# A change to a kernel

A Trainium2 kernel in raw Bass. Each change is traced through the code before it is run; then its result is given, and at the end why.

## The inputs

From the reference program:

~~~python
kernel_name = 'mk_hybrid_d2_jaxref_r8_a6b881'
~~~

The reference program's inputs, by name, type and shape:

~~~text
L0_attn_a_x: float32 [2, 1024, 128]
L0_attn_a_Wq: float32 [128, 128]
L0_attn_a_bq: float32 [128]
L0_attn_a_Wk: float32 [128, 128]
L0_attn_a_bk: float32 [128]
L0_attn_a_Wv: float32 [128, 128]
L0_attn_a_bv: float32 [128]
L0_attn_a_Wo: float32 [128, 128]
L0_attn_a_bo: float32 [128]
L0_attn_b_wqk: float32 [128, 128]
L0_attn_b_wov: float32 [128, 128]
L0_ffn_gate_w: float32 [8, 128]
L0_ffn_w1: float32 [8, 128, 128]
L0_ffn_b1: float32 [8, 128]
L0_ffn_w2: float32 [8, 128, 128]
L0_ffn_b2: float32 [8, 128]
L0_ffn_w3: float32 [8, 128, 128]
L0_ffn_b3: float32 [8, 128]
L0_ffn_sw1: float32 [256, 128]
L0_ffn_sw2: float32 [256, 128]
L0_ffn_sw3: float32 [128, 256]
L1_attn_a_Wq: float32 [128, 128]
L1_attn_a_bq: float32 [128]
L1_attn_a_Wk: float32 [128, 128]
L1_attn_a_bk: float32 [128]
L1_attn_a_Wv: float32 [128, 128]
L1_attn_a_bv: float32 [128]
L1_attn_a_Wo: float32 [128, 128]
L1_attn_a_bo: float32 [128]
L1_attn_a_pos_emb: float32 [1, 8, 125]
L1_attn_b_qA: float32 [4, 4, 4]
L1_attn_b_qS: float32 [4, 32, 32]
L1_attn_b_qb: float32 [128]
L1_attn_b_kA: float32 [4, 4, 4]
L1_attn_b_kS: float32 [4, 32, 32]
L1_attn_b_kb: float32 [128]
L1_attn_b_vA: float32 [4, 4, 4]
L1_attn_b_vS: float32 [4, 32, 32]
L1_attn_b_vb: float32 [128]
L1_attn_b_oA: float32 [4, 4, 4]
L1_attn_b_oS: float32 [4, 32, 32]
L1_attn_b_ob: float32 [128]
L1_attn_b_g1: float32 [128]
L1_attn_b_b1: float32 [128]
L1_attn_b_g2: float32 [128]
L1_attn_b_b2: float32 [128]
L1_ffn_Wqkv: float32 [6, 128, 3072]
L1_ffn_q_scale: float32 [6, 64]
L1_ffn_k_scale: float32 [6, 64]
L1_ffn_Wo: float32 [6, 1024, 128]
L1_ffn_ln_g: float32 [6, 128]
L1_ffn_ln_b: float32 [6, 128]
L1_ffn_W1: float32 [6, 128, 682]
L1_ffn_b1: float32 [6, 682]
L1_ffn_W2: float32 [6, 341, 128]
L1_ffn_b2: float32 [6, 128]
~~~

## The kernel

This version passes the check below. Parts that the changes do not touch are left out, as marked.

~~~python
from contextlib import ExitStack
import numpy as np
import concourse.bass as bass
from concourse import mybir
F32 = mybir.dt.float32
BF16 = mybir.dt.bfloat16
ALU = mybir.AluOpType
ACT = mybir.ActivationFunctionType
AX = mybir.AxisListType.X
P = 128
B, L, D = 2, 1024, 128
NT = B * L // P
# ... lines 13 to 17 left out
A_WIN, A_H, A_DH = 64, 16, 8
E_N, I_SH = 8, 256
H, DH = 16, 8
DEPTH, LH, LD, LW = 6, 16, 64, 32
# ... lines 22 to 29 left out
        self.engine, self.sem, self.n = engine, sem, 0
# ... lines 31 to 35 left out
def build(nc, t, out):
    ctx = ExitStack()
    with ctx:
        te, ve, ac, gp, sp = nc.tensor, nc.vector, nc.scalar, nc.gpsimd, nc.sync
# ... lines 40 to 50 left out
        PS = ctx.enter_context(nc.psum_tensor("PS", [P, 8, 512], F32))
        def flat(a, b):
            return PS[:, a:b, :].rearrange("p a b -> p (a b)")
        X = sb("X", P, NT, D)
# ... lines 55 to 64 left out
        wo = sb("l_wo", P, 2, LH // 2, D)
# ... lines 66 to 102 left out
        def load_attention(l, k):
# ... lines 104 to 106 left out
            else:
                half = slice((k - 12) * 4, (k - 11) * 4)
                sp.dma_start(wo[:, l % 2, half, :], t["l_wo"][l % DEPTH].rearrange("(c p) d -> p c d", p=P)[:, half, :]).then_inc(w_attn, 16)
# ... lines 110 to 154 left out
            load_ffn(0)
            sp.wait_ge(early_in, 16 * len(pairs))
        def norm_stats(g, src):
            par = g % 2
            for j in range(4):
                m = ve.bn_stats(stats[:, par, j, :], src[:, 4 * g + j, :])
            V.step(m)
            V.wait()
            for j in range(4):
                m = ve.bn_aggr(meanvar[:, par, j, :], stats[:, par, j, :])
            V.step(m)
            V.wait()
            ve.tensor_scalar(rstd[:, par, :], meanvar[:, par, :, 1], EPS, None, ALU.add).then_inc(var_out)
        def norm_root(g):
            gp.wait_ge(var_out, g + 1)
            gp.tensor_tensor(rstd[:, g % 2, :], rstd[:, g % 2, :], minus_half[:, 0:4], ALU.pow).then_inc(rstd_out)
        def norm_apply(g, src, xn, turned=True, affine=None):
            par = g % 2
            ve.wait_ge(rstd_out, g + 1)
            if turned and g >= 2:
                ve.wait_ge(turn_mm, g - 1)
            V.wait()
            for j in range(4):
                m = ve.tensor_scalar(xn[:, j, :], src[:, 4 * g + j, :], meanvar[:, par, j, 0:1], rstd[:, par, j:j + 1],
                                     ALU.subtract, ALU.mult)
            if affine is not None:
                gain, shift = affine
                V.step(m)
                V.wait()
                V.step(ve.tensor_tensor(xn, xn, over(gain[:, :], 1, [P, 4, D]), ALU.mult))
                V.wait()
                m = ve.tensor_tensor(xn, xn, over(shift[:, :], 1, [P, 4, D]), ALU.add)
            m.then_inc(xn_out)
        def norm_turn(g, xn):
            te.wait_ge(xn_out, g + 1)
            if g >= 2:
                te.wait_ge(xT_out, g - 1)
            for j in range(4):
                m = te.transpose(PS[:, 7 * (g % 2), j * P:(j + 1) * P], xn[:, j, :], ident[:, :])
            m.then_inc(turn_mm)
        def norm_copy(g, dst, reused=False):
            ac.wait_ge(turn_mm, g + 1)
            if reused and g >= 2:
                ac.wait_ge(xT_free, g - 1)
            ac.copy(dst, PS[:, 7 * (g % 2), :]).then_inc(xT_out)
        def kept_T(g):
            return XNT[:, A_WIN + 512 * g:A_WIN + 512 * (g + 1)]
        def begin():
            sp.dma_start(X[:, :, :], t["x"].rearrange("b (i p) d -> p (b i) d", p=P)).then_inc(loaded, 16)
            sp.dma_start(ident[:, :], t["ident"]).then_inc(loaded, 16)
            G.step(gp.memset(minus_half[:, :], -0.5))
            G.step(gp.memset(XNT[:, 0:A_WIN], 0.0))
            G.wait()
        qk_mm, v_mm, sc_mm, p_turn, pv_mm, o_turn, o_mm = signals("a_qk_mm a_v_mm a_sc_mm a_p_turn a_pv_mm a_o_turn a_o_mm")
        kT_out, qT_out, exp_out, pT_out, oT_out = signals("a_kT_out a_qT_out a_exp_out a_pT_out a_oT_out")
        km_out, vc_out, sub_out, o_out, add_out, bias_out = signals(
            "a_km_out a_vc_out a_sub_out a_o_out a_add_out a_bias_out")
        def window_attention():
            with ExitStack() as own:
                def sl(name, *shape):
                    return own.enter_context(nc.sbuf_tensor("a_" + name, list(shape), F32))
                W_K, VR = A_WIN + P, 4
                wq, wk, wv, wo = (sl(n, P, D) for n in ("wq", "wk", "wv", "wo"))
                bq, bk = sl("bq", P, 1), sl("bk", P, 1)
                bv, bo = sl("bv", P, D), sl("bo", P, D)
                headmask = sl("headmask", P, 4)
                qT = sl("qT", P, 2, P)
                kT = sl("kT", P, W_K)
                kTm = sl("kTm", P, 2, 4, W_K)
                vc = sl("vc", P, VR, 2, A_H, A_DH + 1)
                S = sl("S", P, 2, A_H, P)
                pT = sl("pT", P, 2, A_H, P)
                mx, rs = sl("mx", P, A_H), sl("rs", P, A_H)
                o, oT = sl("o", P, D), sl("oT", P, P)
                G.step(gp.memset(vc[:, :, :, :, :], 1.0))
                G.wait()
                for dst, src in ((wq[:, :], t["a_wqT"]), (wk[:, :], t["a_wkT"]), (wv[:, :], t["a_wvT"]), (wo[:, :], t["a_woT"]),
                                 (headmask[:, :], t["a_headmask"]), (bq[:, :], column("a_bq")), (bk[:, :], column("a_bk")),
                                 (bv[:, :], row("a_bv", D)), (bo[:, :], row("a_bo", D))):
                    sp.dma_start(dst, src).then_inc(loaded, 16)
                sp.wait_ge(loaded, 16 * 11)
                fence()
                load_early()
                def xw(i, a, b):
                    return XNT[:, i * P + a:i * P + b]
                def pe():
                    def project_v(i):
                        if i >= 1:
                            te.wait_ge(vc_out, i)
                        if i >= 3:
                            te.wait_ge(pT_out, 4 * (i - 3) + 3)
                        for c in range(2):
                            m = te.matmul(PS[:, 2, c * P:(c + 1) * P], xw(i, A_WIN * c, A_WIN * c + P), wv[:, :], start=True, stop=True)
                        m.then_inc(v_mm)
                    def project_qk(i):
                        if i >= 5:
                            te.wait_ge(oT_out, i - 4)
                        if i >= 1:
                            te.wait_ge(qT_out, i)
                        te.matmul(PS[:, 0, 0:P], wq[:, :], xw(i, A_WIN, W_K), start=True, stop=True)
                        te.matmul(PS[:, 0, P:P + W_K], wk[:, :], xw(i, 0, W_K), start=True, stop=True).then_inc(qk_mm)
                    def scores(i, k):
                        par = i % 2
                        te.wait_ge(qT_out, i + 1)
                        te.wait_ge(km_out, i + 1)
                        if i >= 1:
                            te.wait_ge(sub_out, 2 * (i - 1) + k + 1)
                        for c in range(2):
                            for g in (2 * k, 2 * k + 1):
                                rows = slice(32 * g, 32 * g + 32)
                                m = te.matmul(PS[A_WIN * c:A_WIN * (c + 1), 4 + g, :], qT[rows, par, A_WIN * c:A_WIN * (c + 1)],
                                              kTm[rows, par, :, A_WIN * c:A_WIN * c + P], start=True, stop=True)
                        m.then_inc(sc_mm)
                    def turn(i, n):
                        te.wait_ge(exp_out, 2 * i + n // 2 + 1)
                        if 4 * i + n >= 2:
                            te.wait_ge(pT_out, 4 * i + n - 1)
                        if n == 0:
                            te.wait_ge(vc_out, min(i + 3, NT))
                        if i >= 3 and n == 1:
                            te.wait_ge(add_out, i - 2)
                        for h in range(4):
                            m = te.transpose(PS[:, 2 + n % 2, h * P:(h + 1) * P], S[:, i % 2, 4 * n + h, :], ident[:, :])
                        m.then_inc(p_turn)
                    def values(i, n):
                        te.wait_ge(vc_out, i + 1)
                        te.wait_ge(pT_out, 4 * i + n + 1)
                        if i >= 1 and n == 0:
                            te.wait_ge(o_out, i)
                        for h in range(4 * n, 4 * n + 4):
                            for c in range(2):
                                m = te.matmul(PS[A_WIN * c:A_WIN * (c + 1), 1, h * (A_DH + 1):(h + 1) * (A_DH + 1)],
                                              pT[:, i % 2, h, A_WIN * c:A_WIN * (c + 1)], vc[:, i % VR, c, h, :],
                                              start=True, stop=True)
                        if n == 3:
                            m.then_inc(pv_mm)
                    def turn_o(i):
                        te.wait_ge(o_out, i + 1)
                        te.wait_ge(qT_out, min(i + 5, NT))
                        te.transpose(PS[:, 0, 0:P], o[:, :], ident[:, :]).then_inc(o_turn)
                    def output(i):
                        te.wait_ge(oT_out, i + 1)
                        te.wait_ge(pT_out, 4 * min(i + 3, NT))
                        if i >= 1:
                            te.wait_ge(add_out, i)
                        te.matmul(PS[:, 3, 0:D], oT[:, :], wo[:, :], start=True, stop=True).then_inc(o_mm)
                    for g in range(NG):
                        norm_turn(g, xn4[:, g % 2, :, :])
                    te.wait_ge(xT_out, NG)
                    for i in range(2):
                        project_qk(i)
                        project_v(i)
                    for i in range(NT + 4):
                        turned, valued, out = 1 <= i <= NT, 2 <= i < NT + 2, 3 <= i < NT + 3
                        if i < NT:
                            scores(i, 0)
                        if i >= 4:
                            output(i - 4)
                        if turned:
                            turn(i - 1, 0)
                        if valued:
                            values(i - 2, 0)
                        if out:
                            turn_o(i - 3)
                        if turned:
                            turn(i - 1, 1)
                        if valued:
                            values(i - 2, 1)
                        if i < NT:
                            scores(i, 1)
                        if turned:
                            turn(i - 1, 2)
                        if valued:
                            values(i - 2, 2)
                        if i + 2 < NT:
                            project_qk(i + 2)
                        if turned:
                            turn(i - 1, 3)
                        if valued:
                            values(i - 2, 3)
                        if i + 2 < NT:
                            project_v(i + 2)
                def act():
                    def project(i):
                        ac.wait_ge(qk_mm, i + 1)
                        if i >= 1:
                            ac.wait_ge(km_out, i)
                        ac.activation(kT[:, :], PS[:, 0, P:P + W_K], ACT.Identity, bias=bk[:, 0:1]).then_inc(kT_out)
                        if i >= 2:
                            ac.wait_ge(sc_mm, 2 * (i - 1))
                        ac.activation(qT[:, i % 2, :], PS[:, 0, 0:P], ACT.Identity, bias=bq[:, 0:1]).then_inc(qT_out)
                    def exponent(i, k):
                        sh = S[:, i % 2, 8 * k:8 * k + 8, :]
                        ac.wait_ge(sub_out, 2 * i + k + 1)
                        ac.activation(sh, sh, ACT.Exp, scale=float(A_DH) ** -0.5).then_inc(exp_out)
                    def turned(i, n):
                        ac.wait_ge(p_turn, 4 * i + n + 1)
                        if i >= 2:
                            ac.wait_ge(pv_mm, i - 1)
                        ac.copy(pT[:, i % 2, 4 * n:4 * n + 4, :].rearrange("p a b -> p (a b)"), PS[:, 2 + n % 2, :]).then_inc(pT_out)
                    for g in range(NG):
                        norm_copy(g, kept_T(g))
                    for i in range(2):
                        project(i)
                    for i in range(NT + 3):
                        if 1 <= i <= NT:
                            turned(i - 1, 0)
                        if i >= 3:
                            ac.wait_ge(o_turn, i - 2)
                            if i >= 4:
                                ac.wait_ge(o_mm, i - 3)
                            ac.copy(oT[:, :], PS[:, 0, 0:P]).then_inc(oT_out)
                        if 1 <= i <= NT:
                            turned(i - 1, 1)
                        if i < NT:
                            exponent(i, 0)
                        if 1 <= i <= NT:
                            turned(i - 1, 2)
                        if i + 2 < NT:
                            project(i + 2)
                        if 1 <= i <= NT:
                            turned(i - 1, 3)
                        if i < NT:
                            exponent(i, 1)
                def dve():
                    def values_copy(i):
                        ve.wait_ge(v_mm, i + 1)
                        if i >= VR:
                            ve.wait_ge(pv_mm, i - VR + 1)
                        for c in range(2):
                            m = ve.tensor_tensor(vc[:, i % VR, c, :, 0:A_DH], PS[:, 2, c * P:(c + 1) * P].rearrange("p (h d) -> p h d", h=A_H),
                                                 bv[:, :].rearrange("p (h d) -> p h d", h=A_H), ALU.add)
                        m.then_inc(vc_out)
                    def softmax(i, k):
                        banks = PS[:, 4 + 2 * k:6 + 2 * k, :].rearrange("p b (h k) -> p (b h) k", k=P)
                        m8 = mx[:, 8 * k:8 * k + 8]
                        ve.wait_ge(sc_mm, 2 * i + k + 1)
                        if i % TB == 0:
                            V.step(ve.tensor_scalar(banks[0:A_WIN, :, 0:A_WIN], banks[0:A_WIN, :, 0:A_WIN], NEG, None, ALU.add))
                            V.wait()
                        V.step(ve.tensor_reduce(m8, banks, AX, ALU.max))
                        V.wait()
                        if i >= 2:
                            ve.wait_ge(p_turn, 4 * (i - 1))
                        ve.tensor_tensor(S[:, i % 2, 8 * k:8 * k + 8, :], banks, over(m8, 2, [P, 8, P]), ALU.subtract).then_inc(sub_out)
                    def divide(i):
                        got = PS[:, 1, 0:A_H * (A_DH + 1)].rearrange("p (h d) -> p h d", h=A_H)
                        ve.wait_ge(pv_mm, i + 1)
                        V.step(ve.reciprocal(rs[:, :], got[:, :, A_DH]))
                        V.wait()
                        if i >= 1:
                            ve.wait_ge(o_turn, i)
                        ve.tensor_tensor(o[:, :].rearrange("p (h d) -> p h d", h=A_H), got[:, :, 0:A_DH],
                                         over(rs[:, :], 2, [P, A_H, A_DH]), ALU.mult).then_inc(o_out)
                    def residual(i):
                        ve.wait_ge(o_mm, i + 1)
                        ve.wait_ge(bias_out, 1)
                        ve.tensor_tensor(X[:, i, :], PS[:, 3, 0:D], X[:, i, :], ALU.add).then_inc(add_out)
                    norm_stats(0, X)
                    for g in range(NG):
                        if g < NG - 1:
                            norm_stats(g + 1, X)
                        norm_apply(g, X, xn4[:, g % 2, :, :])
                    for i in range(2):
                        values_copy(i)
                    for i in range(NT + 4):
                        if 3 <= i < NT + 3:
                            divide(i - 3)
                        if i < NT:
                            softmax(i, 0)
                        if i >= 4:
                            residual(i - 4)
                        if i < NT:
                            softmax(i, 1)
                        if i + 2 < NT:
                            values_copy(i + 2)
                def pool():
                    for g in range(NG):
                        norm_root(g)
                    for i in range(NT):
                        par = i % 2
                        gp.wait_ge(kT_out, i + 1)
                        if i >= 2:
                            gp.wait_ge(sc_mm, 2 * (i - 1))
                        gp.tensor_tensor(kTm[:, par, :, :], over(kT[:, :], 1, [P, 4, W_K]),
                                         over(headmask[:, :], 2, [P, 4, W_K]), ALU.mult).then_inc(km_out)
                        if i == 1:
                            gp.wait_ge(xn_out, NG)
                            gp.tensor_tensor(X[:, :, :], X[:, :, :], over(bo[:, :], 1, [P, NT, D]), ALU.add).then_inc(bias_out)
                pe()
                act()
                dve()
                pool()
                fence()
        gate_mm, up_mm, h_turn, y_mm, sg_turn, z_mm = signals("f_gate_mm f_up_mm f_h_turn f_y_mm f_sg_turn f_z_mm")
        sc_exp, silu_out, sgs_out, hT_out, sT_out, x3_out = signals("f_sc_exp f_silu_out f_sgs_out f_hT_out f_sT_out f_x3_out")
        gate_out, scores_out, mask_out, hin_out, sg_out, y_out, y3_out, zadd_out = signals(
            "f_gate_out f_scores_out f_mask_out f_hin_out f_sg_out f_y_out f_y3_out f_zadd_out")
        x3m_out, tree_out = signals("f_x3m_out f_tree_out")
        def mixture(tag):
            with ExitStack() as own:
                def sl(name, *shape):
                    return own.enter_context(nc.sbuf_tensor(tag + name, list(shape), F32))
                gate, w13, w2, sw12, sw3, lower = f_gate, f_w13, f_w2, f_sw12, f_sw3, f_lower
                b1, b2, b3 = f_b1, f_b2, f_b3
                sc = sl("sc", P, NT, E_N)
                mask = sl("mask", P, NT, E_N)
                r1 = sl("r1", P, NT)
                gt, eq = sl("gt", P, NT, E_N * E_N), sl("eq", P, NT, E_N * E_N)
                hin, x3 = sl("hin", P, 2, E_N, D), sl("x3", P, 2, E_N, D)
                hT, y8 = sl("hT", P, E_N, D), sl("y8", P, 2, E_N, D)
                sg, sT = sl("sg", P, I_SH), sl("sT", P, I_SH)
                def xt(i):
                    return XNT[:, A_WIN + i * P:A_WIN + (i + 1) * P]
                def pe():
                    def turn(i):
                        for n, bank in ((0, 6), (1, 5)):
                            te.wait_ge(silu_out, 2 * i + n + 1)
                            if i >= 1 and n == 1:
                                te.wait_ge(y_out, 2 * i)
                            elif i >= 1:
                                te.wait_ge(hT_out, 2 * i - 1)
                            for e in range(4 * n, 4 * n + 4):
                                m = te.transpose(PS[:, bank, (e % 4) * P:(e % 4 + 1) * P], hin[:, i % 2, e, :], ident[:, :])
                            m.then_inc(h_turn)
                    def up(i):
                        for n in range(4):
                            if i >= 1 and n < 2:
                                te.wait_ge(hin_out, 2 * (i - 1) + n + 1)
                            elif i >= 1:
                                te.wait_ge(x3_out, 2 * (i - 1) + n - 1)
                            te.matmul(PS[:, n, :], xt(i), w13[:, n // 2, 4 * (n % 2):4 * (n % 2) + 4, :].rearrange("p e h -> p (e h)"),
                                      start=True, stop=True).then_inc(up_mm)
                        if i >= 1:
                            te.wait_ge(zadd_out, i)
                        te.matmul(PS[:, 4, :], xt(i), sw12[:, :], start=True, stop=True).then_inc(up_mm)
                    def down(i):
                        for n, bank in ((0, 7), (1, 5)):
                            te.wait_ge(hT_out, 2 * i + n + 1)
                            if i >= 1 and n == 0:
                                te.wait_ge(y_out, 2 * i - 1)
                            for e in range(4 * n, 4 * n + 4):
                                m = te.matmul(PS[:, bank, (e % 4) * D:(e % 4 + 1) * D], hT[:, e, :], w2[:, e, :], start=True, stop=True)
                            m.then_inc(y_mm)
                    def shared_turn(i):
                        te.wait_ge(sg_out, i + 1)
                        for j in range(2):
                            m = te.transpose(PS[:, 4, j * P:(j + 1) * P], sg[:, j * P:(j + 1) * P], ident[:, :])
                        m.then_inc(sg_turn)
                    def shared_down(i):
                        te.wait_ge(sT_out, i + 1)
                        for j in range(2):
                            m = te.matmul(PS[:, 4, I_SH:I_SH + D], sT[:, j * P:(j + 1) * P], sw3[:, j, :], start=(j == 0), stop=(j == 1))
                        m.then_inc(z_mm)
                    for g in range(NG):
                        norm_turn(g, xn4[:, g % 2, :, :])
# ... lines 511 to 558 left out
                def dve():
# ... lines 560 to 610 left out
                    norm_stats(0, X)
                    for g in range(NG):
                        if g < NG - 1:
                            norm_stats(g + 1, X)
                        norm_apply(g, X, xn4[:, g % 2, :, :])
# ... lines 616 to 620 left out
                    for i in range(NT + 1):
                        if i:
                            ve.wait_ge(z_mm, i)
                            ve.tensor_tensor(X[:, i - 1, :], PS[:, 4, I_SH:I_SH + D], X[:, i - 1, :], ALU.add).then_inc(zadd_out)
# ... lines 625 to 631 left out
                def pool():
                    for g in range(NG):
                        norm_root(g)
                    for i in range(NT + 1):
# ... lines 636 to 641 left out
                        if i:
# ... lines 643 to 648 left out
                            gp.tensor_tensor(X[:, i - 1, :], X[:, i - 1, :], y[:, 0, :], ALU.add).then_inc(tree_out)
# ... lines 650 to 657 left out
        def causal_attention():
            with ExitStack() as own:
# ... lines 660 to 748 left out
                def dve():
# ... lines 750 to 761 left out
                    def output(i):
# ... lines 763 to 767 left out
                        ve.scalar_tensor_tensor(X[:, i, :], PS[:, 6 + i % 2, 0:D], rs[:, k:k + 1], X[:, i, :], ALU.mult, ALU.add).then_inc(oadd_out)
                    norm_stats(0, X)
                    for g in range(NG):
                        if g < NG - 1:
                            norm_stats(g + 1, X)
                        norm_apply(g, X, xn4[:, g % 2, :, :])
# ... lines 774 to 799 left out
        def cope_attention():
            with ExitStack() as own:
                def sl(name, *shape):
                    return own.enter_context(nc.sbuf_tensor("c_" + name, list(shape), F32))
                w, bqkv, wo, bo, pos_rows = c_w, c_bqkv, c_wo, c_bo, c_pos
# ... lines 805 to 834 left out
                def dve():
# ... lines 836 to 839 left out
                    norm_stats(0, X)
                    for g in range(NG):
                        if g < NG - 1:
                            norm_stats(g + 1, X)
                        norm_apply(g, X, xn4[:, g % 2, :, :])
# ... lines 845 to 903 left out
                def pe_out():
                    for g in range(NG):
# ... lines 906 to 914 left out
                        for j in range(4):
                            m = te.matmul(PS[:, 1 + par, j * P:(j + 1) * P], xT4[:, par, j * P:(j + 1) * P], wo[:, :], start=True, stop=True)
# ... lines 917 to 923 left out
                def pool_out():
                    for g in range(NG):
                        gp.tensor_tensor(group(X, g), group(X, g), over(bo[:, :], 1, [P, 4, D]), ALU.add).then_inc(bias_in)
                def dve_out():
                    for g in range(NG):
                        ve.wait_ge(wo_mm, g + 1)
                        ve.wait_ge(bias_in, g + 1)
                        ve.tensor_tensor(group(X, g), PS[:, 1 + g % 2, :].rearrange("p (j d) -> p j d", j=4), group(X, g), ALU.add).then_inc(wo_out)
# ... lines 932 to 942 left out
        def linear_attention():
            with ExitStack() as own:
                def sl(name, *shape):
                    return own.enter_context(nc.sbuf_tensor("d_" + name, list(shape), F32))
                wq, wk, wv, wo = (d_w[:, m4, :] for m4 in range(4))
# ... lines 948 to 969 left out
                def pe():
# ... lines 971 to 980 left out
                    for r in range(NG + 3):
# ... lines 982 to 1001 left out
                        if u >= 0:
# ... lines 1003 to 1009 left out
                            projected(6, 3, aT, wo).then_inc(do_mm)
                def act():
                    for r in range(NG + 3):
                        if r < NG:
                            ac.wait_ge(dshift_out, 1)
                            for j in range(4):
                                n = tile(r, j)
                                m = ac.activation(xn[:, r, j, :], X[:, n, :], ACT.Identity, scale=root[:, n:n + 1], bias=shift[:, n:n + 1])
# ... lines 1018 to 1043 left out
                def dve():
# ... lines 1045 to 1079 left out
                    for n in range(NT):
                        m = ve.bn_stats(st[:, n, :], X[:, n, :])
# ... lines 1082 to 1093 left out
                    for r in range(NG + 4):
# ... lines 1095 to 1109 left out
                        if u >= 0:
                            ve.wait_ge(do_mm, u + 1)
                            ve.wait_ge(dres_out, u + 1)
                            ve.tensor_tensor(unit(X, u), PS[:, 6, :].rearrange("p (s i d) -> p s i d", s=2, i=2), unit(X, u), ALU.add).then_inc(dx_out)
                def pool():
# ... lines 1115 to 1125 left out
                    for r in range(NG + 3):
# ... lines 1127 to 1130 left out
                        if 0 <= u < NG:
# ... lines 1132 to 1136 left out
                            gp.tensor_tensor(unit(X, u), unit(X, u), pairs(an[:, u, :, :]), ALU.add).then_inc(dres_out)
# ... lines 1138 to 1158 left out
        def local_stack(tag):
            with ExitStack() as own:
# ... lines 1161 to 1178 left out
                O, oT = sl("O", P, 8, 2, LD), sl("oT", P, 8, P)
# ... lines 1180 to 1198 left out
                def pe():
# ... lines 1200 to 1283 left out
                    def output(n):
# ... lines 1285 to 1287 left out
                        for c in range(8):
                            m = te.matmul(PS[:, 5, 0:D], oT[:, c, :], wo[:, layer(n) % 2, c, :], start=(c == 0), stop=(c == 7))
# ... lines 1290 to 1354 left out
                def act():
# ... lines 1356 to 1381 left out
                    def output_turned(n):
                        for b in range(2):
                            ac.wait_ge(ot_turn, 2 * n + b + 1)
                            at_ge(ac, out_pr, n)
                            ac.copy(oT[:, 4 * b:4 * b + 4, :].rearrange("p c q -> p (c q)"), PS[:, 6 + b, :]).then_inc(ot_out)
# ... lines 1387 to 1464 left out
                def dve():
                    def softmax(n):
                        banks = [PS[:, 4 + r, :].rearrange("p (c k) -> p c k", c=8) for r in range(2)]
                        ve.wait_ge(sim_mm, n + 1)
                        at_ge(ve, ms_out, 2 * n)
                        for r in range(2):
                            V.step(ve.tensor_reduce(mx[:, r, :], banks[r], AX, ALU.max))
                        at_ge(ve, w_turn, 2 * (n - 1))
                        ve.wait_ge(dve_own, V.n - 1)
                        ve.tensor_tensor(Pm[:, n % 2, :, 0, :], banks[0], over(mx[:, 0, :], 2, [P, 8, 2 * LW]), ALU.subtract).then_inc(ms_out)
                        V.wait()
                        ve.tensor_tensor(Pm[:, n % 2, :, 1, :], banks[1], over(mx[:, 1, :], 2, [P, 8, 2 * LW]), ALU.subtract).then_inc(ms_out)
# ... lines 1477 to 1541 left out
                    def down_add(g):
# ... lines 1543 to 1546 left out
                        if g >= FG - NG:
                            ve.wait_ge(f_add, g + 1)
                            V.step(ve.tensor_tensor(group(X, g % NG), group(X, g % NG), yg, ALU.add))
                    norm_stats(0, X)
                    for g in range(NG):
                        if g < NG - 1:
                            norm_stats(g + 1, X)
                        norm_apply(g, X, group(Y, g), turned=False)
                    ve.wait_ge(ready, 2)
                    for s in range(-2, 4 * FG + 8):
# ... lines 1557 to 1561 left out
                        if 0 <= s < NL:
                            softmax(s)
# ... lines 1564 to 1724 left out
        sp.dma_start(out.rearrange("b (i p) d -> p (b i) d", p=P), X[:, :, :]).then_inc(loaded, 16)
# ... lines 1726 to 1750 left out
def kernel(**inputs):
# ... lines 1752 to 1772 left out
    for n, src in (("wqkv", "Wqkv"), ("wo", "Wo"), ("qs", "q_scale"), ("ks", "k_scale")):
# ... lines 1774 to 1785 left out
~~~

## The check

Each version is built for the chip and then run in the instruction-level simulator with its race detector on. The run must end, and the outputs must be finite and agree with the reference within bounds. A version can fail by a data race, a semaphore race, a deadlock, NaN or inf, wrong values, a read of memory that it has not written, or a refusal by the build. The simulator fills memory that was never written with NaN and refuses most reads of bytes that still belong to an earlier tile.

## Change 1, to the kernel above

~~~diff
--- before.py
+++ after.py
@@ -235,6 +235,7 @@
                 sp.wait_ge(loaded, 16 * 11)
                 fence()
                 load_early()
+                result = PS[:, 0, P + W_K:2 * P + W_K]
                 def xw(i, a, b):
                     return XNT[:, i * P + a:i * P + b]
                 def pe():
@@ -271,8 +272,6 @@
                             te.wait_ge(pT_out, 4 * i + n - 1)
                         if n == 0:
                             te.wait_ge(vc_out, min(i + 3, NT))
-                        if i >= 3 and n == 1:
-                            te.wait_ge(add_out, i - 2)
                         for h in range(4):
                             m = te.transpose(PS[:, 2 + n % 2, h * P:(h + 1) * P], S[:, i % 2, 4 * n + h, :], ident[:, :])
                         m.then_inc(p_turn)
@@ -294,10 +293,9 @@
                         te.transpose(PS[:, 0, 0:P], o[:, :], ident[:, :]).then_inc(o_turn)
                     def output(i):
                         te.wait_ge(oT_out, i + 1)
-                        te.wait_ge(pT_out, 4 * min(i + 3, NT))
                         if i >= 1:
                             te.wait_ge(add_out, i)
-                        te.matmul(PS[:, 3, 0:D], oT[:, :], wo[:, :], start=True, stop=True).then_inc(o_mm)
+                        te.matmul(result, oT[:, :], wo[:, :], start=True, stop=True).then_inc(o_mm)
                     for g in range(NG):
                         norm_turn(g, xn4[:, g % 2, :, :])
                     te.wait_ge(xT_out, NG)
@@ -409,7 +407,7 @@
                     def residual(i):
                         ve.wait_ge(o_mm, i + 1)
                         ve.wait_ge(bias_out, 1)
-                        ve.tensor_tensor(X[:, i, :], PS[:, 3, 0:D], X[:, i, :], ALU.add).then_inc(add_out)
+                        ve.tensor_tensor(X[:, i, :], result, X[:, i, :], ALU.add).then_inc(add_out)
                     norm_stats(0, X)
                     for g in range(NG):
                         if g < NG - 1:
~~~

### Trace

1. Hunks in order.
 - `result = PS[:, 0, P + W_K:2 * P + W_K]` names bank 0, columns 320:448.
 - `turn` loses its `add_out` wait at n == 1.
 - `output` loses `te.wait_ge(pT_out, 4 * min(i + 3, NT))` and writes `result` instead of bank 3.
 - `residual` reads `result` instead of bank 3.

2. Shape and bytes. W_K = 64 + 128 = 192, so `result` is 128 columns, [128, 128] fp32, ending at 448 of 512. It stays inside one bank. `project_qk` writes 0:128 and 128:320, and `turn_o` writes 0:128. No column is shared. The DVE add has one PSUM input and one SBUF input, which is legal.

3. Accumulation bits. `start=True` in `output` clears the bits of all of bank 0, the zero region. Could that spoil an open group? Every matmul into bank 0 is a single `start=True, stop=True`, and transposes overwrite. Data survives a cleared bit, so values stay right.

4. Earlier contents. `norm_turn` fills bank 0 for even g, and `te.wait_ge(xT_out, NG)` stands before the first projection. `output(i)` itself writes `result` before `residual(i)` reads it under `o_mm >= i + 1`. `output(i)` waits `add_out >= i`, so it never overwrites an unread result.

5. First removed wait. `turn(i, 1)` writes bank 3, which now holds only transposes. ACT's reading is covered by `te.wait_ge(pT_out, 4 * i + n - 1)`. The `add_out` wait guarded the old bank 3 result, so for bank 3 its removal is harmless.

6. Second removed wait, against ACT's reads of bank 0. Take PE trip 5, which calls `output(1)`. The last projection issued was `project_qk(6)` in trip 4, and ACT's `project(6)` reads columns 0:320 of bank 0. The old wait was pT_out >= 4 * 4 = 16, that is `turned(3, 3)`, which ACT issues after `project(6)`. Do other PE waits replace it?
 - `turn(3, 3)` needs pT_out >= 14.
 - `values(2, 3)` needs 12.
 - `project_v(6)` needs pT_out >= 15, which is `turned(3, 2)`, just before `project(6)`.
 - `scores(5, 0)` needs qT_out >= 6 and km_out >= 6, which is `project(5)`.
 - `output(1)` needs oT_out >= 2 and add_out >= 1.
 None reaches qT_out 7. PE may write bank 0 on all partitions while ACT reads it.

7. DVE's reads of bank 0 against the next PE write. In trip 4 PE issues `output(0)`, then `turn(3, 0)`, `values(2, 0)` and `turn_o(1)`, which writes bank 0, columns 0:128. DVE's order in trip 4 is `divide(1)`, `softmax(4, 0)`, `residual(0)`. `turn_o(1)` waits o_out >= 2, which is `divide(1)`, before the residual, and qT_out >= 6, which is ACT. `turn(3, 0)` waits exp_out >= 7, resting on sub_out 7 from trip 3, and vc_out >= 6, from `values_copy(5)` in trip 3. `values(2, 0)` waits o_out >= 2. Nothing says `residual(0)` has finished. `project_qk(6)` waits qT_out >= 6 and oT_out >= 2, also with no `add_out`. The first add_out wait after it is `output(1)` in trip 5. So PE writes and DVE reads of bank 0 are unordered.

8. Could ACT and DVE meet too? `ac.copy(oT[:, :], PS[:, 0, 0:P])` for tile 1 waits on o_turn >= 2 and o_mm >= 1. `residual(0)` waits on o_mm >= 1 as well. Both may read bank 0 together. The Trainium skill's PSUM page counts different-engine pairs on one bank and quadrant as collisions, disjoint columns and read pairs included.

9. The last trip. For i = NT + 3 = 19, `output(15)` waits oT_out >= 16 and add_out >= 15; no projection remains then. The conflicts lie in the earlier trips.

10. Deadlock. The change adds no wait and removes two; each kept increment still happens. Nothing new can cycle.

11. Weighing. Bytes are disjoint and the arithmetic is sound, so wrong values or NaN from overlap are not expected. What breaks is bank exclusion: bank 0 is now used by PE, ACT and DVE, with `residual` unordered against `turn_o` and `project_qk`, and `output` unordered against `project`. The earliest is `residual(0)` against `turn_o(1)` or ACT's copy in trip 4. The forecast is a PSUM bank conflict; the remaining doubt is whether the detector compares only bytes.

Verdict before the run: it fails with a data race (chance of passing: 14 in 100).

### Result

The version failed with a data race.

~~~text
PsumBankConflict: PSUM bank conflict (core 0): PE WRITE(PS) and the earlier Activation READ(PS) both use PSUM bank 0, partitions 0-31, and nothing orders them: the earlier instruction is Activation instruction #35 and engine PE is only synchronized with Activation instructions through #33.
Prior Instruction I-1769 : ACT Activation wait:S[a_sc_mm]>=8 out=[dt.float32@a_qT_set+128:[[256, 128], [1, 128]]] in=[dt.float32@PS_set:[[4096, 128], [1, 128]], dt.float32@a_bq_set:[[1, 128], [1, 1]], 1, 0] func=ActivationFunctionType.Identity  update:S[a_qT_out]++1
Current Instruction I-463 :  PE Matmult wait:S[a_oT_out]>=1 out=[dt.float32@PS_set+320:[[4096, 128], [1, 128]]] in=[dt.float32@a_wo_set:[[128, 128], [1, 128]], dt.float32@a_oT_set:[[128, 128], [1, 128]]] start_tensor_calc=True stop_tensor_calc=True tile_size=(128, 128) tile_position=(0, 0)  update:S[a_o_mm]++1
~~~

## Trying a fix

Step 6 found it. Instruction #35, with a_sc_mm >= 8, is `project(5)`; `output(0)` at PS+320 waits only for a_oT_out >= 1, leaving PE at #33. `output` needs qT_out >= min(i + 6, NT). Step 7's gap needs add_out >= i in `turn_o`, which also cures step 8.

~~~diff
--- before.py
+++ after.py
@@ -291,4 +291,6 @@
                         te.wait_ge(o_out, i + 1)
                         te.wait_ge(qT_out, min(i + 5, NT))
+                        if i >= 1:
+                            te.wait_ge(add_out, i)
                         te.transpose(PS[:, 0, 0:P], o[:, :], ident[:, :]).then_inc(o_turn)
                     def output(i):
@@ -296,4 +298,5 @@
                         if i >= 1:
                             te.wait_ge(add_out, i)
+                        te.wait_ge(qT_out, min(i + 6, NT))
                         te.matmul(result, oT[:, :], wo[:, :], start=True, stop=True).then_inc(o_mm)
                     for g in range(NG):
~~~

`output(i)` now follows `project(i + 5)`, and `turn_o(i)` follows `residual(i - 1)`. The next `project_qk` and ACT's next reads of bank 0 come after that `turn_o`, so they are ordered too. Deadlock is the new risk: `project(i + 5)` needs only PE work up to trip i + 3, and `residual(i - 1)` needs `output(i - 1)`, issued before `turn_o(i)`. Both waits can be met, and min covers the tail. A conflict in left-out lines seems unlikely. Chance of passing: 94 in 100.

The patched version passed the check.

The run confirms, in the simulator and not on a chip, that the two waits together pass. It does not show that either alone is needed. The patch cures the fault and keeps the result in bank 0, with both removed waits still gone. It gives up the overlap of `output` with the latest `project` and of `turn_o` with `residual`. The wait `add_out >= i` left in `output(i)` now repeats the one in `turn_o(i)`.

## Why change 1 failed

The rule, in message and PSUM page of the Trainium skill alike, is per bank and quadrant, disjoint columns included. Before the change the result lay in bank 3, behind the `pT_out` wait in `output` and the `add_out` wait in `turn`, and DVE had no access to bank 0 here. The page says that the hardware does not arbitrate: overlapping accesses raise `PSUM_COLLISION`, and the reader mostly gets wrong data.

The trace in hindsight. Step 6 decided it: the right pair of functions, though one tile late. There `output(1)` against `project(6)` is correct as counted: the old wait was 16, the kept ones reach 15.

Step 11 is false: "The earliest is `residual(0)` against `turn_o(1)` or ACT's copy in trip 4". `output(0)` precedes both in trip 4 and already conflicts with `project(5)`: the kept waits reach pT_out 11, `turned(2, 2)`, where 12, `turned(2, 3)`, would be needed.

The result settles step 11's doubt whether the detector compares only bytes: columns 0:128 and 320:448 were enough. The unordered `residual` of step 7 and the read pair of step 8 are not shown by the run. They follow from the code, and the `add_out` wait in `turn_o` of the patched version orders both.

To carry over. When a matmul result moves to spare columns of another PSUM bank, whether or not waits are dropped, list every engine's accesses to the new bank in the same 32-partition quadrants from the first trip, and check that waits order each pair on different engines, whatever the columns.
